# A change to a kernel

A Trainium2 kernel in raw Bass. Each change is traced through the code before it is run; then its result is given, and at the end why.

## The inputs

From the reference program:

~~~python
kernel_name = 'mk_adj_preln_d2_adj_r2_8fb99b'
~~~

The reference program's inputs, by name, type and shape:

~~~text
x: float32 [2048, 256]
adj: float32 [2048, 2048]
L0_gnn_W_sa: float32 [256, 256]
L0_gnn_a_sa: float32 [1, 512]
L0_gnn_W_gcnb: float32 [256, 256]
L0_gnn_b_gcnb: float32 [256]
L0_gnn_Wa: float32 [1, 512]
L0_gnn_ba: float32 [1]
L0_gnn_Wb: float32 [1, 512]
L0_gnn_bb: float32 [1]
L1_gnn_weight: float32 [256, 256]
L1_gnn_bias: float32 [256]
L1_gnn_node_w: float32 [256, 1]
L1_gnn_edge_w: float32 [256, 256]
~~~

## The kernel

This version passes the check below. Parts that the changes do not touch are left out, as marked.

~~~python
import concourse.bass as bass
from concourse import mybir
from contextlib import ExitStack
def build_two_graph_blocks(nc: bass.Bass, x, adj, adj_t, W_sa, a_sa, W_gcnb, b_gcnb, Wa, ba, Wb, bb,
                           weight, bias, node_w, edge_w, out):
    f32, f32r = mybir.dt.float32, mybir.dt.float32r
    ALU = mybir.AluOpType
    ACT = mybir.ActivationFunctionType
    AX = mybir.AxisListType
    RED = bass.bass_isa.ReduceOp
    P = 128
    N, D = x.shape
    KD = D // P
    NT = N // P
    GT = 4
    GN = GT * P
    NG = N // GN
    PAIRS = NT // 2
    EW = 4
    ER = 4
    ZR = 3
    DX = D + 2
    DE = D + 4
    GCN_AFTER = [2, 4, 6, 7]
    SLOPE = 0.01
    NEG_BIG = 9.0e15
    F32_MAX = 3.0e38
    EPS_LN, EPS_ATT = 1e-5, 1e-5
    ctx = ExitStack()
    with ctx:
        def sb(name, shape, dt=f32, on=ctx):
            return on.enter_context(nc.sbuf_tensor(name, shape, dt))
        def sem(name):
            return ctx.enter_context(nc.semaphore(name))
        x_sb = sb("x_sb", [P, NT, D])
        z_sb = sb("z_sb", [P, ZR, GT, D])
        stage_hi = sb("stage_hi", [P, 2, KD, GN], f32r)
        stage_lo = sb("stage_lo", [P, 2, KD, GN], f32r)
        ident = sb("ident", [P, P])
        stats = sb("stats", [P, NT, 6])
        mean_var = sb("mean_var", [P, NT, 2])
# ... lines 42 to 78 left out
        hh_hi = sb("hh_hi", [P, KD, N], f32r)
        hh_lo = sb("hh_lo", [P, KD, N], f32r)
        s_hl = sb("s_hl", [P, NT, 2, D], f32r)
        w1_hi = sb("w1_hi", [P, KD, 2 * D + 2], f32r)
        w1_lo = sb("w1_lo", [P, KD, 2 * D + 2], f32r)
        mask = sb("mask", [P, 2, N])
        em = sb("em", [P, 2, N])
        pt_hi = sb("pt_hi", [P, 2, NT, P], f32r)
        pt_lo = sb("pt_lo", [P, 2, NT, P], f32r)
        hs_hi = sb("hs_hi", [P, 2, KD, P], f32r)
        hs_lo = sb("hs_lo", [P, 2, KD, P], f32r)
        row_max2 = sb("row_max2", [P, 2, 2])
        neg_max = sb("neg_max", [P, 2])
        row_sum = sb("row_sum", [P, 2])
        row_rsum = sb("row_rsum", [P, 2])
        row_flag = sb("row_flag", [P, 2])
        row_coef = sb("row_coef", [P, 2])
        o_part = sb("o_part", [P, 2, D])
        o_sb = sb("o_sb", [P, 2, D])
# ... lines 98 to 105 left out
        node_att = sb("node_att", [P, NT])
        ps = ctx.enter_context(nc.psum_tensor("ps", [P, 8, GN], f32))
# ... lines 108 to 137 left out
        h1_done, h1_hi, h1_lo = sem("h1_done"), sem("h1_hi"), sem("h1_lo")
# ... lines 139 to 141 left out
            sem("natt_ready"))
        mask_loaded = [sem("mask_loaded0"), sem("mask_loaded1")]
        mask_ready = sem("mask_ready")
        hs_ready = sem("hs_ready")
        e_done = sem("e_done")
        em_ready = sem("em_ready")
        nmax_ready, p_ready = sem("nmax_ready"), sem("p_ready")
        t_done = sem("t_done")
        pthi_ready, ptlo_ready = sem("pthi_ready"), sem("ptlo_ready")
        o_done, op_ready, o_ready = sem("o_done"), sem("op_ready"), sem("o_ready")
        rr_ready, rf_ready, rc_ready = sem("rr_ready"), sem("rf_ready"), sem("rc_ready")
        out_stored = [sem("out_stored0"), sem("out_stored1")]
        xg = x.rearrange("(g t p) d -> g p t d", t=GT, p=P)
        adjt_v = adj_t.rearrange("(q t p) n -> q p t n", q=4, p=P)
        adj_v = adj.rearrange("(t p) n -> t p n", p=P)
        out_v = out.rearrange("(t p) d -> t p d", p=P)
        def z_rows(n):
            if n < NG + 2:
                return z_sb[:, n % ZR, :, :]
            return em[:, n % 2, 0:GT * D].rearrange("p (t d) -> p t d", t=GT)
        def kview(w):
            return w.rearrange("(k p) c -> p k c", p=P)
        def three_products(pe_out, lhs_hi, lhs_lo, rhs_hi, rhs_lo):
            terms = [(lhs_hi, rhs_hi), (lhs_hi, rhs_lo), (lhs_lo, rhs_hi)]
            for n, (a, b) in enumerate(terms):
                for k in range(KD):
                    last = nc.tensor.matmul(pe_out, a(k), b(k), start=(n == 0 and k == 0),
                                            stop=(n == 2 and k == KD - 1))
            return last
        block = ctx.enter_context(nc.Block())
        @block.sync
        def _(sp):
            for g in range(NG):
                sp.dma_start(x_sb[:, g * GT:(g + 1) * GT, :], xg[g]).then_inc(x_loaded[g], 16)
                if g == 0:
                    sp.dma_start(w0_raw[:, :, 0, 0:D], kview(W_sa)).then_inc(w0_loaded, 16)
                    sp.dma_start(a_bc[:, :], a_sa[0].partition_broadcast(P)).then_inc(w0_loaded, 16)
                    sp.dma_start(w0_raw[:, :, 1, 0:D], kview(W_gcnb)).then_inc(w0_loaded, 16)
            sp.dma_start(bgc_bc[:, :], b_gcnb.partition_broadcast(P)).then_inc(vec_loaded, 16)
            sp.dma_start(bias_bc[:, :], bias.partition_broadcast(P)).then_inc(vec_loaded, 16)
            sp.dma_start(gate_bias[:, 0:1], ba.partition_broadcast(P)).then_inc(vec_loaded, 16)
            sp.dma_start(gate_bias[:, 1:2], bb.partition_broadcast(P)).then_inc(vec_loaded, 16)
            sp.dma_start(w1_raw[:, :, 0:D], kview(edge_w)).then_inc(w1_loaded, 16)
            sp.dma_start(w1_raw[:, :, D:2 * D], kview(weight)).then_inc(w1_loaded, 16)
            sp.dma_start(w1_raw[:, :, 2 * D:2 * D + 1], kview(node_w),
                         allow_slow_non_contiguous=True).then_inc(w1_loaded, 16)
            sp.wait_ge(e_used, ER + NG * PAIRS)
            sp.wait_ge(x1_kept, NG)
            for t in range(2):
                sp.dma_start(mask[:, t, :], adj_v[t]).then_inc(mask_loaded[t], 16)
            with sp.Fori(0, NT // 2 - 1) as i:
                for s in range(2):
                    sp.wait_ge(em_ready, i * 4 + 2 * s + 2)
                    sp.dma_start(mask[:, s, :], adj_v[i * 2 + s + 2]).then_inc(mask_loaded[s], 16)
                for s in range(2):
                    sp.wait_ge(o_ready, i * 2 + s + 1)
                    sp.dma_start(out_v[i * 2 + s], o_sb[:, s, :]).then_inc(out_stored[s], 16)
            for s in range(2):
                sp.wait_ge(o_ready, NT - 1 + s)
                sp.dma_start(out_v[NT - 2 + s], o_sb[:, s, :]).then_inc(out_stored[s], 16)
            for s in range(2):
                sp.wait_ge(out_stored[s], 16 * (NT // 2))
        @block.gpsimd
        def _(pool):
            def load_adj_quarter(b, q):
                pool.dma_start(adj_ring[:, q * 4:(q + 1) * 4, :],
                               adjt_v[q][:, :, bass.ds(b * GN, GN)]).then_inc(adj_loaded[q], 16)
            nc.gpsimd.memset(ident[:, :], 0.0).then_inc(ident_z, 1)
            nc.gpsimd.memset(minus_half[:, :], -0.5)
            nc.gpsimd.memset(w0_raw[:, :, 0, D:DX], 0.0)
            nc.gpsimd.memset(w0_raw[:, :, 0, DX + 1:DE], 0.0)
            nc.gpsimd.memset(w1_raw[:, :, 2 * D + 1:2 * D + 2], 0.0)
            pool.wait_ge(ident_z, 1)
            nc.gpsimd.affine_select(out=ident[:, :], in_=ident[:, :], compare_op=ALU.not_equal, fill=1.0, base=0,
                                    pattern=[[-1, P]], channel_multiplier=1).then_inc(consts_ready, 1)
            def group_rstd(n):
                g = n % NG
                sl = slice(g * GT, (g + 1) * GT)
                pool.wait_ge(mv_ready, GT * (n + 1))
                if n >= NG:
                    pool.wait_ge(z_ready, g + 1)
                nc.gpsimd.tensor_scalar(rstd[:, sl], mean_var[:, sl, 1], EPS_LN, None, ALU.add).then_inc(ve_ready, 1)
                pool.wait_ge(ve_ready, n + 1)
                nc.gpsimd.tensor_tensor(rstd[:, sl], rstd[:, sl], minus_half[:, sl], ALU.pow
                                        ).then_inc(rstd_ready, 1)
            for g in range(NG):
                group_rstd(g)
                load_adj_quarter(0, g)
            with pool.Fori(1, NG) as b:
                for q in range(4):
                    pool.wait_ge(adj_pe, b * 4 + (q + 1 - 4))
                    pool.wait_ge(ew_m, b * PAIRS + (2 * q + 2 - PAIRS))
                    load_adj_quarter(b, q)
            for g in range(NG):
                group_rstd(NG + g)
            pool.wait_ge(vec_loaded, 64)
            nc.gpsimd.tensor_scalar(bias_bc[:, :], bias_bc[:, :], 0.5, None, ALU.add).then_inc(xbias_ready, 1)
            pool.wait_ge(xbias_ready, 1)
            for g in range(NG):
                xs = x_sb[:, g * GT:(g + 1) * GT, :]
                pool.wait_ge(z_ready, NG + g + 1)
                if g == NG - 1:
                    pool.wait_ge(x1_kept, NG)
                nc.gpsimd.tensor_tensor(xs, xs, bias_bc[:, :].unsqueeze(1).broadcast_to([P, GT, D]), ALU.add
                                        ).then_inc(xbias_ready, 1)
            def stage_row(i, s):
                nc.gpsimd.tensor_copy(hs_hi[:, s, :, :], hh_hi[:, :, bass.ds(i * P, P)].bitcast(f32))
                nc.gpsimd.tensor_copy(hs_lo[:, s, :, :], hh_lo[:, :, bass.ds(i * P, P)].bitcast(f32)
                                      ).then_inc(hs_ready, 1)
            pool.wait_ge(h1_hi, 2 * NG)
            pool.wait_ge(h1_lo, 2 * NG)
            stage_row(2, 0)
            stage_row(3, 1)
            pool.wait_ge(vmax_s, 1)
            nc.gpsimd.partition_all_reduce(v_gmax[:, :], v_max[:, :], P, RED.max).then_inc(vgmax_s, 1)
            pool.wait_ge(vexp_s, 1)
            nc.gpsimd.partition_all_reduce(v_gsum[:, :], v_sum[:, :], P, RED.add).then_inc(vgsum_s, 1)
            with pool.Fori(2, NT // 2) as i:
                for s in range(2):
                    pool.wait_ge(e_done, i * 4 + (2 * s + 2 - 4))
                    stage_row(i * 2 + s, s)
        @block.scalar
        def _(act):
            def relu_stage(n):
                act.wait_ge(tr_done, n + 1)
                if 2 <= n < NG + 2:
                    act.wait_ge(g_done, GT * min(n - 1, NG))
                if n >= NG + 2:
                    act.wait_ge(s1_done, GT * (n - NG - 1))
                tb = 0 if n < NG else 4
                nc.scalar.activation(stage_hi[:, n % 2, :, :], ps[:, tb:tb + 2, :], ACT.Relu).then_inc(sthi_ready, 1)
            for side in range(2):
                for c, w in enumerate((Wa, Wb)):
                    col = D + 2 * side + c
                    act.dma_start(w0_raw[:, :, 1, col:col + 1],
                                  w[0:1, side * D:(side + 1) * D].rearrange("o (k p) -> p k o", p=P),
                                  allow_slow_non_contiguous=True).then_inc(cols_loaded, 16)
            act.wait_ge(consts_ready, 1)
            act.wait_ge(cols_loaded, 4 * 16)
            act.wait_ge(w0_loaded, 3 * 16)
            act.wait_ge(u_ready, 2 * KD)
            nc.scalar.copy(ul_hi[:, :, :], u_left[:, :].unsqueeze(2).broadcast_to([P, KD, P]))
            nc.scalar.copy(w0_hi[:, :, :, :], w0_raw[:, :, :, :]).then_inc(wsplit_hi, 1)
            relu_stage(0)
            for g in range(NG):
                act.wait_ge(sl_done, g + 1)
                nc.scalar.copy(sl_bc[:, g * GN:(g + 1) * GN], ps[:, 6 + g % 2, :]).then_inc(sl_ready, 1)
                for t in range(GT):
                    if t == 2 and g + 1 < NG:
# ... lines 291 to 293 left out
                    b0 = 2 + 2 * (j % 2)
                    nc.scalar.copy(ab_hi[:, j, :, :], ps[:, b0:b0 + 2, 0:DE]).then_inc(g_hi, 1)
            def score_sum(b, p):
                if p >= PAIRS:
                    b, p = b + 1, p - PAIRS
                for h in range(2):
                    last = nc.scalar.activation(ew[:, p % EW, h, :], sl_bc[:, bass.ds(b * GN, GN)], ACT.Identity,
                                                bias=s_right[:, 2 * p + h:2 * p + h + 1])
                last.then_inc(ew_s, 1)
            def score_exp(b, p):
                act.wait_ge(ew_z, b * PAIRS + p + 1)
                w = ew[:, p % EW, :, :]
                nc.scalar.activation(w, w, ACT.Exp, scale=-1.0).then_inc(ew_x, 1)
            def score_hi(b, p):
                act.wait_ge(ew_m, b * PAIRS + p + 1)
                act.wait_ge(e_used, b * PAIRS + p + 1)
                nc.scalar.copy(e_hi[:, p % ER, :, :], ew[:, p % EW, :, :]).then_inc(ehi_ready, 1)
            def score_block(b, first, last):
                for p in range(PAIRS):
                    if not last or p + 2 < PAIRS:
# ... lines 314 to 330 left out
            def attention_part(b, y):
                act.wait_ge(coef_ready, b + 1)
                for t in range(GT):
                    last = nc.scalar.activation(y[:, t, :], ps[:, t, 0:D], ACT.Copy, scale=coef_a[:, t:t + 1])
                last.then_inc(xa_free, 1)
            def y_tanh(b, y):
                act.wait_ge(y_ready, b + 1)
                nc.scalar.activation(y, y, ACT.Tanh, scale=0.5).then_inc(yt_ready, 1)
            def keep_x1(b, y):
                act.wait_ge(x1_ready, b + 1)
                nc.scalar.copy(x_sb[:, bass.ds(b * GT, GT), :], y).then_inc(x1_kept, 1)
            act.wait_ge(sr_ready, 1)
            act.wait_ge(sl_ready, NG)
# ... lines 344 to 351 left out
            act.wait_ge(w1_loaded, 48)
            nc.scalar.copy(w1_hi[:, :, :], w1_raw[:, :, :]).then_inc(w1_hi_s, 1)
            act.wait_ge(tr_done, NG + 1)
            attention_part(NG - 1, y_end)
            for g in range(NG):
                for m in range(KD):
                    n = g * KD + m
                    act.wait_ge(h1_done, n + 1)
                    nc.scalar.copy(hh_hi[:, m, g * GN:(g + 1) * GN], ps[:, 6 + m, :]).then_inc(h1_hi, 1)
                if g < NG - 1:
                    relu_stage(NG + g + 1)
                if g == 0:
                    y_tanh(NG - 1, y_end)
                for t in range(GT):
                    j = g * GT + t
                    act.wait_ge(s1_done, j + 1)
                    nc.scalar.copy(s_hl[:, j, 0, :], ps[:, t, 0:D]).then_inc(s1_hi, 1)
                if g == 0:
                    keep_x1(NG - 1, y_end)
            def make_mask(s, n):
                act.wait_ge(mask_loaded[s], n)
                nc.scalar.activation(mask[:, s, :], mask[:, s, :], ACT.Copy, bias=-NEG_BIG, scale=NEG_BIG
                                     ).then_inc(mask_ready, 1)
            def exp_row(i, s):
                act.wait_ge(nmax_ready, i + 1)
                nc.scalar.activation(em[:, s, :], em[:, s, :], ACT.Exp, bias=neg_max[:, s:s + 1],
                                     accum_out=row_sum[:, s:s + 1]).then_inc(p_ready, 1)
            def transposed_hi(i, s, q):
                act.wait_ge(t_done, i * 4 + q + 1)
                nc.scalar.copy(pt_hi[:, s, 4 * q:4 * q + 4, :],
                               ps[:, 4 + q % 2, :].rearrange("p (t c) -> p t c", t=4)).then_inc(pthi_ready, 1)
            make_mask(0, 16)
            make_mask(1, 16)
            exp_row(0, 0)
            act.wait_ge(vneg_s, 1)
            nc.scalar.activation(v_exp[:, :], v_sb[:, :], ACT.Exp, bias=v_ngmax[:, 0:1],
                                 accum_out=v_sum[:, :]).then_inc(vexp_s, 1)
            with act.Fori(0, NT // 2 - 1) as i:
                for s in range(2):
                    for q in range(4):
                        transposed_hi(i * 2 + s, s, q)
                    make_mask(s, i * 16 + 32)
                    exp_row(i * 2 + s + 1, 1 - s)
            for s in range(2):
                for q in range(4):
                    transposed_hi(NT - 2 + s, s, q)
                if s == 0:
                    exp_row(NT - 1, 1)
        @block.vector
        def _(dve):
            dve.sem_inc(elo_ready, EW)
# ... lines 403 to 405 left out
            def group_stats(g):
                dve.wait_ge(x_loaded[g], 16)
                for j in range(g * GT, (g + 1) * GT):
                    nc.vector.bn_stats(stats[:, j, :], x_sb[:, j, :]).then_inc(stats_d, 1)
                for j in range(g * GT, (g + 1) * GT):
                    dve.wait_ge(stats_d, j + 1)
                    nc.vector.bn_aggr(mean_var[:, j, :], stats[:, j, :]).then_inc(mv_ready, 1)
            def normalise(n):
# ... lines 414 to 416 left out
                if ZR <= n < NG + 2:
                    dve.wait_ge(tr_done, n - ZR + 1)
                for t in range(GT):
                    j = g * GT + t
# ... lines 421 to 423 left out
            def relu_stage_lo(n):
                dve.wait_ge(sthi_ready, n + 1)
                tb = 0 if n < NG else 4
                nc.vector.scalar_tensor_tensor(out=stage_lo[:, n % 2, :, :], in0=ps[:, tb:tb + 2, :], scalar=0.0,
                                               in1=stage_hi[:, n % 2, :, :].bitcast(f32), op0=ALU.max,
                                               op1=ALU.subtract).then_inc(stlo_ready, 1)
            def score_weights():
                dve.wait_ge(w0_loaded, 3 * 16)
                for k in range(KD):
                    for side, dst in enumerate((u_left[:, k:k + 1], w0_raw[:, k, 0, DX:DX + 1])):
                        nc.vector.tensor_tensor_reduce(out=u_junk[:, 2 * k + side, :], in0=w0_raw[:, k, 0, 0:D],
                                                       in1=a_bc[:, side * D:(side + 1) * D], scale=1.0, scalar=0.0,
                                                       op0=ALU.mult, op1=ALU.add, accum_out=dst).then_inc(u_ready, 1)
            def split_weights_lo():
                dve.wait_ge(u_ready, 2 * KD)
                ul_b = u_left[:, :].unsqueeze(2).broadcast_to([P, KD, P])
                dve.wait_ge(wsplit_hi, 1)
                nc.vector.tensor_tensor(ul_lo[:, :, :], ul_b, ul_hi[:, :, :].bitcast(f32), ALU.subtract)
                nc.vector.tensor_tensor(w0_lo[:, :, :, :], w0_raw[:, :, :, :], w0_hi[:, :, :, :].bitcast(f32),
                                        ALU.subtract).then_inc(wsplit, 1)
            group_stats(0)
            score_weights()
# ... lines 446 to 451 left out
            for g in range(NG):
                for t in range(GT):
# ... lines 454 to 458 left out
                    nc.vector.tensor_tensor(ab_lo[:, j, :, :], ps[:, b0:b0 + 2, 0:DE],
                                            ab_hi[:, j, :, :].bitcast(f32), ALU.subtract).then_inc(g_lo, 1)
                    if t == 2 and g + 2 < NG:
                        normalise(g + 2)
# ... lines 463 to 476 left out
            def leaky_relu(b, p):
                if p >= PAIRS:
                    b, p = b + 1, p - PAIRS
                dve.wait_ge(ew_s, b * PAIRS + p + 1)
                w = ew[:, p % EW, :, :]
                nc.vector.scalar_tensor_tensor(out=w, in0=w, scalar=SLOPE, in1=w, op0=ALU.mult, op1=ALU.max
                                               ).then_inc(ew_z, 1)
            def mask_pair(b, p):
                if p >= PAIRS:
                    b, p = b + 1, p - PAIRS
                if p % 2 == 0:
                    dve.wait_ge(adj_loaded[p // 2], b * 16 + 16)
                dve.wait_ge(ew_x, b * PAIRS + p + 1)
                w = ew[:, p % EW, :, :]
                nc.vector.scalar_tensor_tensor(out=w, in0=w, scalar=F32_MAX,
                                               in1=adj_ring[:, 2 * p:2 * p + 2, :].bitcast(f32), op0=ALU.min,
                                               op1=ALU.mult).then_inc(ew_m, 1)
            def score_lo(b, p):
                dve.wait_ge(ehi_ready, b * PAIRS + p + 1)
                nc.vector.tensor_tensor(e_lo[:, p % ER, :, :], ew[:, p % EW, :, :],
                                        e_hi[:, p % ER, :, :].bitcast(f32), ALU.subtract).then_inc(elo_ready, 1)
            def read_gcn(b):
                dve.wait_ge(adj_pe, b * 4 + 4)
                nc.vector.tensor_tensor(gate_z[:, :, :], ps[:, 4:8, D:DX], gate_x[:, bass.ds(b * GT, GT), :], ALU.add
                                        ).then_inc(gz_ready, 1)
                nc.vector.tensor_tensor(yb, ps[:, 4:8, 0:D], bgc_bc[:, :].unsqueeze(1).broadcast_to([P, GT, D]),
                                        ALU.add).then_inc(xb_free, 1)
            def make_gates(b):
                dve.wait_ge(gt_ready, b + 1)
                nc.vector.tensor_scalar(gate[:, :, :], gate_t[:, :, :], 0.5, 0.5, ALU.mult, ALU.add
                                        ).then_inc(gate_ready, 1)
            def attention_coefs(b):
                dve.wait_ge(e_used, b * PAIRS + (ER + PAIRS))
                dve.wait_ge(gate_ready, b + 1)
                nc.vector.tensor_scalar(e_sum[:, :], ps[:, 0:4, D], EPS_ATT, None, ALU.add).then_inc(esum_ready, 1)
                dve.wait_ge(esum_ready, b + 1)
                nc.vector.reciprocal(e_rsum[:, :], e_sum[:, :]).then_inc(ersum_ready, 1)
                dve.wait_ge(ersum_ready, b + 1)
                nc.vector.tensor_tensor(coef_a[:, :], e_rsum[:, :], gate[:, :, 0], ALU.mult).then_inc(coef_ready, 1)
            def make_y(b, y):
                dve.wait_ge(xa_free, b + 2)
                for t in range(GT):
                    last = nc.vector.scalar_tensor_tensor(out=y[:, t, :], in0=yb[:, t, :], scalar=gate[:, t, 1:2],
                                                          in1=y[:, t, :], op0=ALU.mult, op1=ALU.add)
                last.then_inc(y_ready, 1)
            def update_x(b, y):
                dve.wait_ge(yt_ready, b + 1)
                nc.vector.scalar_tensor_tensor(out=y, in0=y, scalar=0.5, in1=x_sb[:, bass.ds(b * GT, GT), :],
                                               op0=ALU.mult, op1=ALU.add).then_inc(x1_ready, 1)
# ... lines 526 to 574 left out
            for g in range(NG):
                for m in range(KD):
                    n = g * KD + m
                    if m == KD - 1 and g < NG - 1:
                        relu_stage_lo(NG + g + 1)
                    dve.wait_ge(h1_hi, n + 1)
                    nc.vector.tensor_tensor(hh_lo[:, m, g * GN:(g + 1) * GN], ps[:, 6 + m, :],
                                            hh_hi[:, m, g * GN:(g + 1) * GN].bitcast(f32), ALU.subtract
                                            ).then_inc(h1_lo, 1)
                if g == 0:
                    update_x(NG - 1, y_end)
# ... lines 586 to 588 left out
                for t in range(GT):
# ... lines 590 to 592 left out
                    nc.vector.tensor_tensor(s_hl[:, j, 1, :], ps[:, t, 0:D], s_hl[:, j, 0, :].bitcast(f32),
                                            ALU.subtract).then_inc(s1_lo, 1)
            dve.wait_ge(s1_lo, NT)
            nc.vector.tensor_reduce(v_max[:, :], v_sb[:, :], AX.X, ALU.max).then_inc(vmax_s, 1)
            def masked_half(i, s, h):
                dve.wait_ge(e_done, i * 2 + h + 1)
                dve.wait_ge(mask_ready, i + 1)
                if not (isinstance(i, int) and i == 0 and h == 0):
                    dve.wait_ge(em_ready, i * 2 + h)
                nc.vector.memset(wait_cell[:, :], 0.0)
                nc.vector.tensor_tensor_reduce(
                    out=em[:, s, h * 1024:(h + 1) * 1024], in0=ps[:, 2 * h:2 * h + 2, :],
                    in1=mask[:, s, h * 1024:(h + 1) * 1024].rearrange("p (a b) -> p a b", a=2),
                    scale=1.0, scalar=-3.0e38, op0=ALU.add, op1=ALU.max,
                    accum_out=row_max2[:, s, h:h + 1]).then_inc(em_ready, 1)
            def row_maximum(i, s):
                dve.wait_ge(em_ready, i * 2 + 2)
                nc.vector.tensor_reduce(neg_max[:, s:s + 1], row_max2[:, s, :], AX.X, ALU.max, negate=True
                                        ).then_inc(nmax_ready, 1)
            def transposed_lo(i, s, q):
                dve.wait_ge(pthi_ready, i * 4 + q + 1)
                nc.vector.tensor_tensor(pt_lo[:, s, 4 * q:4 * q + 4, :],
                                        ps[:, 4 + q % 2, :].rearrange("p (t c) -> p t c", t=4),
                                        pt_hi[:, s, 4 * q:4 * q + 4, :].bitcast(f32), ALU.subtract
                                        ).then_inc(ptlo_ready, 1)
            def finish_row(i, s, stored):
                dve.wait_ge(p_ready, i + 1)
                nc.vector.reciprocal(row_rsum[:, s:s + 1], row_sum[:, s:s + 1]).then_inc(rr_ready, 1)
                nc.vector.tensor_scalar(row_flag[:, s:s + 1], neg_max[:, s:s + 1], 0.5 * NEG_BIG,
                                        node_att[:, bass.ds(i, 1)], ALU.is_lt, ALU.mult).then_inc(rf_ready, 1)
                dve.wait_ge(rr_ready, i + 1)
                dve.wait_ge(rf_ready, i + 1)
                nc.vector.tensor_tensor(row_coef[:, s:s + 1], row_rsum[:, s:s + 1], row_flag[:, s:s + 1], ALU.mult
                                        ).then_inc(rc_ready, 1)
                dve.wait_ge(rc_ready, i + 1)
                dve.wait_ge(o_done, i + 1)
                if stored is not None:
                    dve.wait_ge(out_stored[s], stored)
                nc.vector.scalar_tensor_tensor(out=o_part[:, s, :], in0=ps[:, 6 + s, D:2 * D],
                                               scalar=row_coef[:, s:s + 1], in1=x_sb[:, bass.ds(i, 1), :].squeeze(1),
                                               op0=ALU.mult, op1=ALU.add).then_inc(op_ready, 1)
                dve.wait_ge(op_ready, i + 1)
                nc.vector.scalar_tensor_tensor(out=o_sb[:, s, :], in0=ps[:, 6 + s, 0:D],
                                               scalar=row_coef[:, s:s + 1], in1=o_part[:, s, :],
                                               op0=ALU.mult, op1=ALU.add).then_inc(o_ready, 1)
            def node_attention():
                dve.wait_ge(vgsum_s, 1)
                nc.vector.reciprocal(v_rsum[:, :], v_gsum[:, :]).then_inc(vr_s, 1)
                dve.wait_ge(vr_s, 1)
                nc.vector.tensor_scalar(node_att[:, :], v_exp[:, :], v_rsum[:, 0:1], None, ALU.mult
                                        ).then_inc(natt_ready, 1)
                dve.wait_ge(natt_ready, 1)
                dve.wait_ge(xbias_ready, NG + 1)
            def row_pair_step(i, s, stored):
                masked_half(i + 1, 1 - s, 0)
                transposed_lo(i, s, 0)
                transposed_lo(i, s, 1)
                masked_half(i + 1, 1 - s, 1)
                row_maximum(i + 1, 1 - s)
                transposed_lo(i, s, 2)
                transposed_lo(i, s, 3)
                if isinstance(i, int) and i == 0:
                    node_attention()
                finish_row(i, s, stored)
            masked_half(0, 0, 0)
            masked_half(0, 0, 1)
            row_maximum(0, 0)
            dve.wait_ge(vgmax_s, 1)
            nc.vector.tensor_scalar(v_ngmax[:, :], v_gmax[:, :], -1.0, None, ALU.mult).then_inc(vneg_s, 1)
            row_pair_step(0, 0, None)
            row_pair_step(1, 1, None)
            with dve.Fori(1, NT // 2 - 1) as i:
                for s in range(2):
                    row_pair_step(i * 2 + s, s, i * 16)
            row_pair_step(NT - 2, 0, 16 * (NT // 2 - 1))
            for q in range(4):
                transposed_lo(NT - 1, 1, q)
            finish_row(NT - 1, 1, 16 * (NT // 2 - 1))
        @block.tensor
        def _(pe):
            def transpose_group(n):
                tb = 0 if n < NG else 4
                pe.wait_ge(z_ready, n + 1)
                if n == 0:
                    pe.wait_ge(consts_ready, 1)
                if n == NG:
                    pe.wait_ge(xb_free, NG + 1)
                if n >= 1:
                    pe.wait_ge(sthi_ready, n)
                    pe.wait_ge(stlo_ready, n)
                for t in range(GT):
                    for k in range(KD):
                        last = nc.tensor.transpose(ps[:, tb + k, t * P:(t + 1) * P],
                                                   z_rows(n)[:, t, k * P:(k + 1) * P], ident[:, :])
                last.then_inc(tr_done, 1)
            def stage(part, n, cols):
                return lambda k: part[:, n % 2, k, cols]
            transpose_group(0)
            for g in range(NG):
# ... lines 692 to 698 left out
                three_products(ps[:, 6 + g % 2, :], lambda k: ul_hi[:, k, :], lambda k: ul_lo[:, k, :],
                               stage(stage_hi, g, every), stage(stage_lo, g, every)).then_inc(sl_done, 1)
                for t in range(GT):
                    if t == 2 and g + 1 < NG:
# ... lines 703 to 754 left out
            for g in range(NG):
# ... lines 756 to 759 left out
                for m in range(KD):
                    if g >= 1:
                        pe.wait_ge(h1_lo, (g - 1) * KD + m + 1)
                    rows = slice(m * P, (m + 1) * P)
                    three_products(ps[:, 6 + m, :], lambda k: w1_hi[:, k, rows], lambda k: w1_lo[:, k, rows],
                                   stage(stage_hi, n, every), stage(stage_lo, n, every)).then_inc(h1_done, 1)
                if g < NG - 1:
                    transpose_group(n + 1)
                for t in range(GT):
# ... lines 769 to 773 left out
                    wide = slice(D, 2 * D + 2)
                    three_products(ps[:, t, 0:DX], stage(stage_hi, n, cols), stage(stage_lo, n, cols),
                                   lambda k: w1_hi[:, k, wide], lambda k: w1_lo[:, k, wide]).then_inc(s1_done, 1)
            def score_half(i, s, h):
                if isinstance(i, int) and i < 2:
                    rows = slice(i * P, (i + 1) * P)
                    lhs_hi, lhs_lo = (lambda k: hh_hi[:, k, rows]), (lambda k: hh_lo[:, k, rows])
                else:
                    lhs_hi, lhs_lo = (lambda k: hs_hi[:, s, k, :]), (lambda k: hs_lo[:, s, k, :])
                if isinstance(i, int) and i == 0:
                    pe.wait_ge(s1_lo, NT - 2 + 2 * h)
                else:
                    pe.wait_ge(em_ready, i * 2 + (h - 1))
                for c in range(2 * h, 2 * h + 2):
                    cols = slice(c * GN, (c + 1) * GN)
                    last = three_products(ps[:, c, :], lhs_hi, lhs_lo, lambda k: hh_hi[:, k, cols],
                                          lambda k: hh_lo[:, k, cols])
                last.then_inc(e_done, 1)
            def transpose_quarter(i, s, q, first):
                if q >= 2 or not first:
                    pe.wait_ge(ptlo_ready, i * 4 + (q - 1))
                for t in range(4):
                    last = nc.tensor.transpose(ps[:, 4 + q % 2, t * P:(t + 1) * P],
                                               em[:, s, (4 * q + t) * P:(4 * q + t + 1) * P], ident[:, :])
                last.then_inc(t_done, 1)
            def row_products(i, s, first):
                if not first:
                    pe.wait_ge(o_ready, i - 1)
                for q in range(4):
                    pe.wait_ge(ptlo_ready, i * 4 + q + 1)
                    for j in range(4 * q, 4 * q + 4):
                        def hi_product():
                            return nc.tensor.matmul(ps[:, 6 + s, :], pt_hi[:, s, j, :], s_hl[:, j, :, :],
                                                    start=(j == 0), stop=(j == NT - 1))
                        if j == 0:
                            hi_product()
                        last = nc.tensor.matmul(ps[:, 6 + s, 0:D], pt_lo[:, s, j, :], s_hl[:, j, 0, :], start=False,
                                                stop=False)
                        if j > 0:
                            last = hi_product()
                last.then_inc(o_done, 1)
            def row_step(i, s, first, first_o):
                if not (isinstance(i, int) and i == 0):
                    pe.wait_ge(hs_ready, i)
                score_half(i + 1, 1 - s, 0)
                pe.wait_ge(p_ready, i + 1)
                transpose_quarter(i, s, 0, first)
                transpose_quarter(i, s, 1, first)
                score_half(i + 1, 1 - s, 1)
                transpose_quarter(i, s, 2, first)
                transpose_quarter(i, s, 3, first)
                row_products(i, s, first_o)
            pe.wait_ge(h1_lo, KD * NG)
            score_half(0, 0, 0)
            score_half(0, 0, 1)
            row_step(0, 0, True, True)
            row_step(1, 1, False, True)
            with pe.Fori(1, NT // 2 - 1) as i:
                for s in range(2):
                    row_step(i * 2 + s, s, False, False)
            row_step(NT - 2, 0, False, False)
            pe.wait_ge(p_ready, NT)
            for q in range(4):
                transpose_quarter(NT - 1, 1, q, False)
            row_products(NT - 1, 1, False)
_INS = ["x", "adj", "adj_t", "L0_gnn_W_sa", "L0_gnn_a_sa", "L0_gnn_W_gcnb", "L0_gnn_b_gcnb", "L0_gnn_Wa", "L0_gnn_ba",
        "L0_gnn_Wb", "L0_gnn_bb", "L1_gnn_weight", "L1_gnn_bias", "L1_gnn_node_w", "L1_gnn_edge_w"]
def kernel(**inputs):
    import numpy as _np
    import concourse.bacc as _bacc
    from concourse import mybir as _mybir
    from concourse.bass_utils import run_bass_kernel_spmd as _run
    nc = _bacc.Bacc("TRN2", target_bir_lowering=False, num_devices=1)
    arrays, args = {}, []
    for name in _INS:
        a = _np.asarray(inputs["adj"]).T if name == "adj_t" else inputs[name]
        a = _np.ascontiguousarray(a)
        arrays[f"in_{name}_dram"] = a
        args.append(nc.dram_tensor(f"in_{name}_dram", a.shape, _mybir.dt.from_np(a.dtype), kind="ExternalInput").ap())
    x = arrays["in_x_dram"]
    args.append(nc.dram_tensor("out_0_dram", x.shape, _mybir.dt.from_np(x.dtype), kind="ExternalOutput").ap())
    build_two_graph_blocks(nc, *args)
    r = _run(nc, [arrays], core_ids=[0])
    return r.results[0]["out_0_dram"]
~~~

## The check

Each version is built for the chip and then run in the instruction-level simulator with its race detector on. The run must end, and the outputs must be finite and agree with the reference within bounds. A version can fail by a data race, a semaphore race, a deadlock, NaN or inf, wrong values, a read of memory that it has not written, or a refusal by the build. The simulator fills memory that was never written with NaN and refuses most reads of bytes that still belong to an earlier tile.

## Change 1, to the kernel above

~~~diff
--- before.py
+++ after.py
@@ -22,6 +22,8 @@
     DX = D + 2
     DE = D + 4
     GCN_AFTER = [2, 4, 6, 7]
+    HALF = NT // 2
+    KEPT_A = 56
     SLOPE = 0.01
     NEG_BIG = 9.0e15
     F32_MAX = 3.0e38
@@ -33,9 +35,12 @@
         def sem(name):
             return ctx.enter_context(nc.semaphore(name))
         x_sb = sb("x_sb", [P, NT, D])
-        z_sb = sb("z_sb", [P, ZR, GT, D])
-        stage_hi = sb("stage_hi", [P, 2, KD, GN], f32r)
-        stage_lo = sb("stage_lo", [P, 2, KD, GN], f32r)
+        early = ExitStack()
+        with early:
+            z_sb = sb("z_sb", [P, ZR, GT, D], f32, early)
+            stage_hi = sb("stage_hi", [P, 2, KD, GN], f32r, early)
+            stage_lo = sb("stage_lo", [P, 2, KD, GN], f32r, early)
+        kept_a = sb("kept_a", [P, KEPT_A, P])
         ident = sb("ident", [P, P])
         stats = sb("stats", [P, NT, 6])
         mean_var = sb("mean_var", [P, NT, 2])
@@ -83,10 +88,9 @@
         w1_lo = sb("w1_lo", [P, KD, 2 * D + 2], f32r)
         mask = sb("mask", [P, 2, N])
         em = sb("em", [P, 2, N])
-        pt_hi = sb("pt_hi", [P, 2, NT, P], f32r)
-        pt_lo = sb("pt_lo", [P, 2, NT, P], f32r)
-        hs_hi = sb("hs_hi", [P, 2, KD, P], f32r)
-        hs_lo = sb("hs_lo", [P, 2, KD, P], f32r)
+        pt_hi = sb("pt_hi", [P, NT, P], f32r)
+        pt_lo = sb("pt_lo", [P, NT, P], f32r)
+        kept_b = sb("kept_b", [P, 11 + 10 + 9 + 8, P])
         row_max2 = sb("row_max2", [P, 2, 2])
         neg_max = sb("neg_max", [P, 2])
         row_sum = sb("row_sum", [P, 2])
@@ -142,7 +146,7 @@
             sem("natt_ready"))
         mask_loaded = [sem("mask_loaded0"), sem("mask_loaded1")]
         mask_ready = sem("mask_ready")
-        hs_ready = sem("hs_ready")
+        kept_ready = sem("kept_ready")
         e_done = sem("e_done")
         em_ready = sem("em_ready")
         nmax_ready, p_ready = sem("nmax_ready"), sem("p_ready")
@@ -159,6 +163,18 @@
             if n < NG + 2:
                 return z_sb[:, n % ZR, :, :]
             return em[:, n % 2, 0:GT * D].rearrange("p (t d) -> p t d", t=GT)
+        def kept_strip(i, k0, k1):
+            r = i % HALF
+            at = sum(NT - 1 - n for n in range(r if r < 4 else 4))
+            if r >= 4:
+                at = sum(NT - 1 - n for n in range(4, r))
+            home = kept_a if r < 4 else kept_b
+            return home[:, at + k0 - i - 1:at + k1 - i - 1, :]
+        def kept_span(i, h):
+            return max(i + 1, h * HALF), (h + 1) * HALF
+        def kept_count(i, h):
+            spans = [(n, g) for n in range(i + 1) for g in range(2) if (n, g) <= (i, h)]
+            return sum(k0 < k1 for k0, k1 in (kept_span(n, g) for n, g in spans))
         def kview(w):
             return w.rearrange("(k p) c -> p k c", p=P)
         def three_products(pe_out, lhs_hi, lhs_lo, rhs_hi, rhs_lo):
@@ -189,16 +205,13 @@
             sp.wait_ge(x1_kept, NG)
             for t in range(2):
                 sp.dma_start(mask[:, t, :], adj_v[t]).then_inc(mask_loaded[t], 16)
-            with sp.Fori(0, NT // 2 - 1) as i:
-                for s in range(2):
-                    sp.wait_ge(em_ready, i * 4 + 2 * s + 2)
-                    sp.dma_start(mask[:, s, :], adj_v[i * 2 + s + 2]).then_inc(mask_loaded[s], 16)
-                for s in range(2):
-                    sp.wait_ge(o_ready, i * 2 + s + 1)
-                    sp.dma_start(out_v[i * 2 + s], o_sb[:, s, :]).then_inc(out_stored[s], 16)
-            for s in range(2):
-                sp.wait_ge(o_ready, NT - 1 + s)
-                sp.dma_start(out_v[NT - 2 + s], o_sb[:, s, :]).then_inc(out_stored[s], 16)
+            for i in range(NT + 1):
+                if i + 2 < NT:
+                    sp.wait_ge(em_ready, 2 * i + 2)
+                    sp.dma_start(mask[:, i % 2, :], adj_v[i + 2]).then_inc(mask_loaded[i % 2], 16)
+                if i >= 1:
+                    sp.wait_ge(o_ready, i)
+                    sp.dma_start(out_v[i - 1], o_sb[:, (i - 1) % 2, :]).then_inc(out_stored[(i - 1) % 2], 16)
             for s in range(2):
                 sp.wait_ge(out_stored[s], 16 * (NT // 2))
         @block.gpsimd
@@ -244,22 +257,10 @@
                     pool.wait_ge(x1_kept, NG)
                 nc.gpsimd.tensor_tensor(xs, xs, bias_bc[:, :].unsqueeze(1).broadcast_to([P, GT, D]), ALU.add
                                         ).then_inc(xbias_ready, 1)
-            def stage_row(i, s):
-                nc.gpsimd.tensor_copy(hs_hi[:, s, :, :], hh_hi[:, :, bass.ds(i * P, P)].bitcast(f32))
-                nc.gpsimd.tensor_copy(hs_lo[:, s, :, :], hh_lo[:, :, bass.ds(i * P, P)].bitcast(f32)
-                                      ).then_inc(hs_ready, 1)
-            pool.wait_ge(h1_hi, 2 * NG)
-            pool.wait_ge(h1_lo, 2 * NG)
-            stage_row(2, 0)
-            stage_row(3, 1)
             pool.wait_ge(vmax_s, 1)
             nc.gpsimd.partition_all_reduce(v_gmax[:, :], v_max[:, :], P, RED.max).then_inc(vgmax_s, 1)
             pool.wait_ge(vexp_s, 1)
             nc.gpsimd.partition_all_reduce(v_gsum[:, :], v_sum[:, :], P, RED.add).then_inc(vgsum_s, 1)
-            with pool.Fori(2, NT // 2) as i:
-                for s in range(2):
-                    pool.wait_ge(e_done, i * 4 + (2 * s + 2 - 4))
-                    stage_row(i * 2 + s, s)
         @block.scalar
         def _(act):
             def relu_stage(n):
@@ -376,27 +377,37 @@
                 act.wait_ge(nmax_ready, i + 1)
                 nc.scalar.activation(em[:, s, :], em[:, s, :], ACT.Exp, bias=neg_max[:, s:s + 1],
                                      accum_out=row_sum[:, s:s + 1]).then_inc(p_ready, 1)
-            def transposed_hi(i, s, q):
+            def transposed_hi(i, q):
                 act.wait_ge(t_done, i * 4 + q + 1)
-                nc.scalar.copy(pt_hi[:, s, 4 * q:4 * q + 4, :],
+                nc.scalar.copy(pt_hi[:, 4 * q:4 * q + 4, :],
                                ps[:, 4 + q % 2, :].rearrange("p (t c) -> p t c", t=4)).then_inc(pthi_ready, 1)
+            def keep_scores(i, h):
+                k0, k1 = kept_span(i, h)
+                if k0 < k1:
+                    act.wait_ge(em_ready, 2 * i + h + 1)
+                    strip = ps[:, 0:4, :].rearrange("p c (t n) -> p (c t) n", n=P)
+                    nc.scalar.copy(kept_strip(i, k0, k1), strip[:, k0:k1, :]).then_inc(kept_ready, 1)
             make_mask(0, 16)
             make_mask(1, 16)
+            keep_scores(0, 0)
             exp_row(0, 0)
+            keep_scores(0, 1)
             act.wait_ge(vneg_s, 1)
             nc.scalar.activation(v_exp[:, :], v_sb[:, :], ACT.Exp, bias=v_ngmax[:, 0:1],
                                  accum_out=v_sum[:, :]).then_inc(vexp_s, 1)
-            with act.Fori(0, NT // 2 - 1) as i:
-                for s in range(2):
-                    for q in range(4):
-                        transposed_hi(i * 2 + s, s, q)
-                    make_mask(s, i * 16 + 32)
-                    exp_row(i * 2 + s + 1, 1 - s)
-            for s in range(2):
-                for q in range(4):
-                    transposed_hi(NT - 2 + s, s, q)
-                if s == 0:
-                    exp_row(NT - 1, 1)
+            for i in range(NT):
+                transposed_hi(i, 0)
+                transposed_hi(i, 1)
+                if i + 1 < NT:
+                    keep_scores(i + 1, 0)
+                transposed_hi(i, 2)
+                transposed_hi(i, 3)
+                if i + 1 < NT:
+                    keep_scores(i + 1, 1)
+                if i + 2 < NT:
+                    make_mask(i % 2, 16 * (i // 2 + 2))
+                if i + 1 < NT:
+                    exp_row(i + 1, (i + 1) % 2)
         @block.vector
         def _(dve):
             dve.sem_inc(elo_ready, EW)
@@ -597,7 +608,7 @@
             def masked_half(i, s, h):
                 dve.wait_ge(e_done, i * 2 + h + 1)
                 dve.wait_ge(mask_ready, i + 1)
-                if not (isinstance(i, int) and i == 0 and h == 0):
+                if i > 0 or h > 0:
                     dve.wait_ge(em_ready, i * 2 + h)
                 nc.vector.memset(wait_cell[:, :], 0.0)
                 nc.vector.tensor_tensor_reduce(
@@ -609,17 +620,17 @@
                 dve.wait_ge(em_ready, i * 2 + 2)
                 nc.vector.tensor_reduce(neg_max[:, s:s + 1], row_max2[:, s, :], AX.X, ALU.max, negate=True
                                         ).then_inc(nmax_ready, 1)
-            def transposed_lo(i, s, q):
+            def transposed_lo(i, q):
                 dve.wait_ge(pthi_ready, i * 4 + q + 1)
-                nc.vector.tensor_tensor(pt_lo[:, s, 4 * q:4 * q + 4, :],
+                nc.vector.tensor_tensor(pt_lo[:, 4 * q:4 * q + 4, :],
                                         ps[:, 4 + q % 2, :].rearrange("p (t c) -> p t c", t=4),
-                                        pt_hi[:, s, 4 * q:4 * q + 4, :].bitcast(f32), ALU.subtract
+                                        pt_hi[:, 4 * q:4 * q + 4, :].bitcast(f32), ALU.subtract
                                         ).then_inc(ptlo_ready, 1)
             def finish_row(i, s, stored):
                 dve.wait_ge(p_ready, i + 1)
                 nc.vector.reciprocal(row_rsum[:, s:s + 1], row_sum[:, s:s + 1]).then_inc(rr_ready, 1)
                 nc.vector.tensor_scalar(row_flag[:, s:s + 1], neg_max[:, s:s + 1], 0.5 * NEG_BIG,
-                                        node_att[:, bass.ds(i, 1)], ALU.is_lt, ALU.mult).then_inc(rf_ready, 1)
+                                        node_att[:, i:i + 1], ALU.is_lt, ALU.mult).then_inc(rf_ready, 1)
                 dve.wait_ge(rr_ready, i + 1)
                 dve.wait_ge(rf_ready, i + 1)
                 nc.vector.tensor_tensor(row_coef[:, s:s + 1], row_rsum[:, s:s + 1], row_flag[:, s:s + 1], ALU.mult
@@ -629,7 +640,7 @@
                 if stored is not None:
                     dve.wait_ge(out_stored[s], stored)
                 nc.vector.scalar_tensor_tensor(out=o_part[:, s, :], in0=ps[:, 6 + s, D:2 * D],
-                                               scalar=row_coef[:, s:s + 1], in1=x_sb[:, bass.ds(i, 1), :].squeeze(1),
+                                               scalar=row_coef[:, s:s + 1], in1=x_sb[:, i, :],
                                                op0=ALU.mult, op1=ALU.add).then_inc(op_ready, 1)
                 dve.wait_ge(op_ready, i + 1)
                 nc.vector.scalar_tensor_tensor(out=o_sb[:, s, :], in0=ps[:, 6 + s, 0:D],
@@ -643,31 +654,27 @@
                                         ).then_inc(natt_ready, 1)
                 dve.wait_ge(natt_ready, 1)
                 dve.wait_ge(xbias_ready, NG + 1)
-            def row_pair_step(i, s, stored):
-                masked_half(i + 1, 1 - s, 0)
-                transposed_lo(i, s, 0)
-                transposed_lo(i, s, 1)
-                masked_half(i + 1, 1 - s, 1)
-                row_maximum(i + 1, 1 - s)
-                transposed_lo(i, s, 2)
-                transposed_lo(i, s, 3)
-                if isinstance(i, int) and i == 0:
+            def row_step(i):
+                s = i % 2
+                if i + 1 < NT:
+                    masked_half(i + 1, 1 - s, 0)
+                transposed_lo(i, 0)
+                transposed_lo(i, 1)
+                if i + 1 < NT:
+                    masked_half(i + 1, 1 - s, 1)
+                    row_maximum(i + 1, 1 - s)
+                transposed_lo(i, 2)
+                transposed_lo(i, 3)
+                if i == 0:
                     node_attention()
-                finish_row(i, s, stored)
+                finish_row(i, s, 16 * (i // 2) if i >= 2 else None)
             masked_half(0, 0, 0)
             masked_half(0, 0, 1)
             row_maximum(0, 0)
             dve.wait_ge(vgmax_s, 1)
             nc.vector.tensor_scalar(v_ngmax[:, :], v_gmax[:, :], -1.0, None, ALU.mult).then_inc(vneg_s, 1)
-            row_pair_step(0, 0, None)
-            row_pair_step(1, 1, None)
-            with dve.Fori(1, NT // 2 - 1) as i:
-                for s in range(2):
-                    row_pair_step(i * 2 + s, s, i * 16)
-            row_pair_step(NT - 2, 0, 16 * (NT // 2 - 1))
-            for q in range(4):
-                transposed_lo(NT - 1, 1, q)
-            finish_row(NT - 1, 1, 16 * (NT // 2 - 1))
+            for i in range(NT):
+                row_step(i)
         @block.tensor
         def _(pe):
             def transpose_group(n):
@@ -774,68 +781,63 @@
                     wide = slice(D, 2 * D + 2)
                     three_products(ps[:, t, 0:DX], stage(stage_hi, n, cols), stage(stage_lo, n, cols),
                                    lambda k: w1_hi[:, k, wide], lambda k: w1_lo[:, k, wide]).then_inc(s1_done, 1)
-            def score_half(i, s, h):
-                if isinstance(i, int) and i < 2:
-                    rows = slice(i * P, (i + 1) * P)
-                    lhs_hi, lhs_lo = (lambda k: hh_hi[:, k, rows]), (lambda k: hh_lo[:, k, rows])
-                else:
-                    lhs_hi, lhs_lo = (lambda k: hs_hi[:, s, k, :]), (lambda k: hs_lo[:, s, k, :])
-                if isinstance(i, int) and i == 0:
+            def score_half(i, h):
+                if i == 0:
                     pe.wait_ge(s1_lo, NT - 2 + 2 * h)
                 else:
-                    pe.wait_ge(em_ready, i * 2 + (h - 1))
+                    pe.wait_ge(em_ready, 2 * i + (h - 1))
+                    pe.wait_ge(kept_ready, kept_count(i - 1, h))
+                rows = slice(i * P, (i + 1) * P)
                 for c in range(2 * h, 2 * h + 2):
-                    cols = slice(c * GN, (c + 1) * GN)
-                    last = three_products(ps[:, c, :], lhs_hi, lhs_lo, lambda k: hh_hi[:, k, cols],
-                                          lambda k: hh_lo[:, k, cols])
+                    for j in range(4 * c, min(4 * c + 4, i)):
+                        t = j - 4 * c
+                        last = nc.tensor.transpose(ps[:, c, t * P:(t + 1) * P], kept_strip(j, i, i + 1).squeeze(1),
+                                                   ident[:, :])
+                    j0 = max(4 * c, i)
+                    if j0 < 4 * c + 4:
+                        cols = slice(j0 * P, (c + 1) * GN)
+                        last = three_products(ps[:, c, (j0 - 4 * c) * P:GN], lambda k: hh_hi[:, k, rows],
+                                              lambda k: hh_lo[:, k, rows], lambda k: hh_hi[:, k, cols],
+                                              lambda k: hh_lo[:, k, cols])
                 last.then_inc(e_done, 1)
-            def transpose_quarter(i, s, q, first):
-                if q >= 2 or not first:
+            def transpose_quarter(i, q):
+                if i > 0 or q >= 2:
                     pe.wait_ge(ptlo_ready, i * 4 + (q - 1))
                 for t in range(4):
-                    last = nc.tensor.transpose(ps[:, 4 + q % 2, t * P:(t + 1) * P],
-                                               em[:, s, (4 * q + t) * P:(4 * q + t + 1) * P], ident[:, :])
+                    j = 4 * q + t
+                    last = nc.tensor.transpose(ps[:, 4 + q % 2, t * P:(t + 1) * P], em[:, i % 2, j * P:(j + 1) * P],
+                                               ident[:, :])
                 last.then_inc(t_done, 1)
-            def row_products(i, s, first):
-                if not first:
+            def row_products(i):
+                if i >= 2:
                     pe.wait_ge(o_ready, i - 1)
                 for q in range(4):
                     pe.wait_ge(ptlo_ready, i * 4 + q + 1)
                     for j in range(4 * q, 4 * q + 4):
                         def hi_product():
-                            return nc.tensor.matmul(ps[:, 6 + s, :], pt_hi[:, s, j, :], s_hl[:, j, :, :],
+                            return nc.tensor.matmul(ps[:, 6 + i % 2, :], pt_hi[:, j, :], s_hl[:, j, :, :],
                                                     start=(j == 0), stop=(j == NT - 1))
                         if j == 0:
                             hi_product()
-                        last = nc.tensor.matmul(ps[:, 6 + s, 0:D], pt_lo[:, s, j, :], s_hl[:, j, 0, :], start=False,
+                        last = nc.tensor.matmul(ps[:, 6 + i % 2, 0:D], pt_lo[:, j, :], s_hl[:, j, 0, :], start=False,
                                                 stop=False)
                         if j > 0:
                             last = hi_product()
                 last.then_inc(o_done, 1)
-            def row_step(i, s, first, first_o):
-                if not (isinstance(i, int) and i == 0):
-                    pe.wait_ge(hs_ready, i)
-                score_half(i + 1, 1 - s, 0)
+            pe.wait_ge(h1_lo, KD * NG)
+            score_half(0, 0)
+            score_half(0, 1)
+            for i in range(NT):
+                if i + 1 < NT:
+                    score_half(i + 1, 0)
                 pe.wait_ge(p_ready, i + 1)
-                transpose_quarter(i, s, 0, first)
-                transpose_quarter(i, s, 1, first)
-                score_half(i + 1, 1 - s, 1)
-                transpose_quarter(i, s, 2, first)
-                transpose_quarter(i, s, 3, first)
-                row_products(i, s, first_o)
-            pe.wait_ge(h1_lo, KD * NG)
-            score_half(0, 0, 0)
-            score_half(0, 0, 1)
-            row_step(0, 0, True, True)
-            row_step(1, 1, False, True)
-            with pe.Fori(1, NT // 2 - 1) as i:
-                for s in range(2):
-                    row_step(i * 2 + s, s, False, False)
-            row_step(NT - 2, 0, False, False)
-            pe.wait_ge(p_ready, NT)
-            for q in range(4):
-                transpose_quarter(NT - 1, 1, q, False)
-            row_products(NT - 1, 1, False)
+                transpose_quarter(i, 0)
+                transpose_quarter(i, 1)
+                if i + 1 < NT:
+                    score_half(i + 1, 1)
+                transpose_quarter(i, 2)
+                transpose_quarter(i, 3)
+                row_products(i)
 _INS = ["x", "adj", "adj_t", "L0_gnn_W_sa", "L0_gnn_a_sa", "L0_gnn_W_gcnb", "L0_gnn_b_gcnb", "L0_gnn_Wa", "L0_gnn_ba",
         "L0_gnn_Wb", "L0_gnn_bb", "L1_gnn_weight", "L1_gnn_bias", "L1_gnn_node_w", "L1_gnn_edge_w"]
 def kernel(**inputs):
~~~

### Trace

1. The diff, hunk by hunk. Slices fix N=2048, D=256, so KD=2, NT=16, GN=512, NG=4, HALF=8.
 - Constants `HALF`, `KEPT_A = 56`.
 - `z_sb`, `stage_hi`, `stage_lo` move to an `early` stack that closes; `kept_a` follows them.
 - `pt_hi`/`pt_lo` lose their double buffer; `hs_*` go; `kept_b` of 38 blocks comes.
 - `hs_ready` becomes `kept_ready`.
 - Helpers `kept_strip`, `kept_span`, `kept_count`.
 - SP: unrolled mask loads and stores.
 - Pool: `stage_row` removed, with its waits on h1_hi, h1_lo and e_done.
 - ACT: `keep_scores` added, loop unrolled.
 - DVE: unrolled, `pt` indices changed.
 - PE: `score_half` transposes kept blocks for columns left of the diagonal and multiplies only the rest.

2. Space. The early buffers take 3·4·256·4 = 12288, plus two of 2·2·512·4 = 8192, in all 28672 bytes per partition. `kept_a` takes 56·128·4 = 28672, the same. The `pt` pair gives back 16384 and the `hs` pair 4096; `kept_b` takes 38·512 = 19456. The net is 1024 bytes less, so space closes.

3. Does `kept_a` overwrite live stage or z bytes? Its first writer is `keep_scores(0, 0)` behind `act.wait_ge(em_ready, 2 * i + h + 1)` = 1. That increment follows DVE's e_done ≥ 1, which follows PE's `pe.wait_ge(h1_lo, KD * NG)` and every earlier stage matmul in PE order. DVE's stage work also precedes its first masked half. Closed by the em_ready wait.

4. Strip indices. Row 0 starts at 0, row 1 at 15, row 2 at 29, row 3 at 42 with 12 blocks, ending at 54 ≤ 56. In `kept_b`, rows 4 to 7 start at 0, 11, 21, 30; row 7 has 8 blocks and ends at 38. Row 8 reuses slots 0..6, formerly row 0's columns 1..7; row 9 reuses 15..20, row 1's columns 2..7. Those columns are consumed by rows up to 7. Row 8's write waits em_ready ≥ 18, hence e_done ≥ 18, after PE read them. In bounds, and reuse is ordered.

5. Values. The score of row i against block j is the transpose of row j against block i, since hi·hi, hi·lo and lo·hi together form a symmetric set. `keep_scores` copies `ps` before masking, as masked_half writes only `em`. Within one bank the transposes come first and the product group starts later over other columns; the Trainium skill's PSUM page says `first_mm` clears bits and not data, so the transposed columns survive. Values hold if reads come after writes.

6. PSUM reuse. `score_half(i,h)` waits em_ready 2i+h-1, which is masked_half(i-1,h), and kept_ready `kept_count(i - 1, h)`, which counts nonempty copies through (i-1,h). ACT issues copies in the order (0,0), (0,1), (1,0), and so on, matching the lexicographic count. So banks 2h, 2h+1 are free of both readers. keep_scores reads the banks after masked_half of that half. No bank conflict here.

7. Does the same wait also cover the kept data that PE reads? The wait is by h, the half being written, but the strip read is `kept_strip(j, i, i + 1)`, column block i, which row j saved in half i//8.
 - i=1, h=0: reads (0,1), saved by keep (0,0); count 1 covers it.
 - i=7, h=0: reads (6,7), saved by keep (6,0); kept_count(6,0) includes it.
 - i=8, h=0: c=1 runs `range(4, min(8, 8))`, so j reaches 7 and reads (7,8). That block is saved by keep (7,1), span `max(8, 8)` to 16.

8. The number at i=8, h=0. kept_count(7,0): half 0 is nonempty for rows 0..6, giving 7; (7,0) is `8, 8`, empty; half 1 for rows 0..6 gives 7. Total 14. keep (7,1) is the 15th increment. The wait passes without it. Slot read: 30+8-7-1 = 30; keep (7,1) writes slots 30..37 of `kept_b`. Same bytes.

9. Does another path order them? Before `score_half(8, 0)` PE has waited p_ready ≥ 7, ptlo_ready ≥ 28, o_ready ≥ 5 and em_ready ≥ 15. ACT's order in its i=6 trip is transposed_hi(6,3), keep_scores(7,1), make_mask, exp_row(7). ptlo_ready 28 depends on pthi of (6,3), which precedes the keep. p_ready 8 follows the keep, but PE waits for it only after `score_half(8, 0)`. em_ready 15 is masked_half(7,0); the mask chain for row 8 does come after the keep, yet feeds em_ready 17. DVE never waits kept_ready. Nothing orders ACT's write of slot 30 before PE's read.

10. Other rows. i=9, h=0 reads (7,9) with kept_count(8,0), which includes (7,1); i=9, h=1 reads (8,9) with kept_count(8,1). Only row 8 is exposed.

11. Single `pt` buffer: transposed_hi(i,q) waits t_done 4i+q+1, and PE issues those transposes after row_products(i-1), whose matmuls complete in order as the skill's TensorE page states. DVE follows pthi_ready. Closed.

12. SP and mask: the load of row i+2 waits em_ready 2i+2, both halves of row i; the store of row i-1 waits o_ready i. make_mask waits 16·(i//2+2): 32 for row 2, the second load into slot 0. The removed Pool waits guarded only hs. No cycle appears: each keep waits a masked half whose scores PE issues earlier in the trip.

13. Weighing. On timing, PE still has the tail of row_products(6) to run while ACT copies 1024 elements, so the values may well arrive in time; an early read would meet never-written bytes, as slot 30 has no earlier writer. The missing order exists on every schedule, so the race detector should report the ACT write against the PE transpose read of `kept_b`. The forecast is a data race at row 8, half 0.

Verdict before the run: it fails with a data race (chance of passing: 4 in 100).

### Result

The version failed with a data race.

~~~text
RaceCondition: Single-core race (core 0)
READ(kept_b) without proper synchronization with prior op WRITE(kept_b) which is Activation instruction #274, but this READ is only synchronized with Activation instructions through #273.
Prior Instruction I-768 : ACT TensorCopy wait:S[em_ready]>=16 out=[dt.float32@kept_b_set+3840:[[4864, 128], [1, 1024]]] in=[dt.float32@ps_set+1024:[[4096, 128], [1, 1024]]]  update:S[kept_ready]++1
Current Instruction I-3821 :  PE Matmult out=[dt.float32@ps_set+896:[[4096, 128], [1, 128]]] in=[dt.float32@ident_set:[[128, 128], [1, 128]], dt.float32@kept_b_set+3840:[[4864, 128], [1, 128]]] start_tensor_calc=True stop_tensor_calc=True is_transpose=True tile_size=(128, 128) tile_position=(0, 0)  update:S[e_done]++1
~~~

## Trying a fix

Steps 7 to 9 found this: PE's I-3821 reads slot 30 of `kept_b` (offset 3840) in `score_half(8, 0)`, having waited only for count 14. The write is ACT's I-768, `keep_scores(7, 1)`. A repair must make row 8, half 0 wait for count 15.

~~~diff
--- before.py
+++ after.py
@@ -787,5 +787,5 @@
                 else:
                     pe.wait_ge(em_ready, 2 * i + (h - 1))
-                    pe.wait_ge(kept_ready, kept_count(i - 1, h))
+                    pe.wait_ge(kept_ready, kept_count(i - 1, 1 if i == HALF else h))
                 rows = slice(i * P, (i + 1) * P)
                 for c in range(2 * h, 2 * h + 2):
~~~

At i=8, h=0 the wait becomes `kept_count(7, 1)` = 15, so slot 30 is written before it is read; other rows keep their covering counts. The new risk is a deadlock, but the fifteenth copy needs only em_ready 16 and t_done 28, both fed by PE work of trip 6. Slot reuse from row 8 on follows em_ready 18. A second fault hidden behind this one is possible but not seen in the printed lines. Chance of passing: 92 in 100.

The patched version passed the check.

The run confirms that this one wait was the fault; the patched version was not run on a chip. The patch cures it, gives up only the overlap of PE's row 8, half 0 with the copy, and no other printed place needs it. The try's "A repair must make row 8, half 0 wait for count 15" is too strict: any wait that puts the read after the copy would do, for example one on `p_ready` 8 before `score_half(8, 0)`, since ACT gives that increment after the copy.

## Why change 1 failed

The rule comes from the code and the message: a read on another engine must be ordered after the completion of the write of its bytes, for example by a wait whose count reaches the writer's increment or by another chain of waits that shows the write complete. Here the count stopped one short and no other chain existed. Before the change, `score_half` read only `hh` and `hs` data, guarded by `h1_lo` and `hs_ready`. A chip is exposed too: the Trainium skill's architecture page says engines are independent and unsynchronized access to the same memory is a real hazard. Whether a chip's timing would return stale bytes is not run.

The trace in hindsight. Steps 7 to 9 decided it.

Step 5 is false in "copies `ps` before masking, as masked_half writes only `em`": `keep_scores` waits for `em_ready`, so it copies after that half is masked, and masked_half also writes `row_max2` and `wait_cell`. Its conclusion stands, because `ps` is left unmasked.

Step 13's "slot 30 has no earlier writer" holds for the printed `kept_b` writes, but lines 42 to 78 are left out, so what those bytes held before is a guess. The patched version, which differs in the wait alone, settles space, strip indices, the single `pt` buffer and the symmetric values for the simulator.

To carry over. When a count wait that guards reuse of a buffer half is also made to guard data saved by an earlier step, check the count for the producer of the data read, especially at the row where the reader's half and the producer's half differ.
